# A change to a kernel

A Trainium2 kernel in Tile for eight cores. Each change is traced through the code before it is run; then its result is given, and at the end why.

## The inputs

From the reference program:

~~~python
kernel_name = 'mk_conv_preact_d2_conv_nchw32_r2_8fecf5'
~~~

The reference program's inputs, by name, type and shape, before any split over the cores:

~~~text
x: bfloat16 [8, 32, 192, 192]
L0_conv_w_off: bfloat16 [64, 32, 3, 3]
L0_conv_b_off: bfloat16 [64]
L0_conv_w_dcn: bfloat16 [32, 32, 3, 3]
L0_conv_b_dcn: bfloat16 [32]
L1_conv_w1: bfloat16 [32, 64]
L1_conv_b1: bfloat16 [64]
L1_conv_w2: bfloat16 [64, 288]
L1_conv_b2: bfloat16 [288]
~~~

## The kernel

This version passes the check below.

~~~python
import contextlib
import ml_dtypes
import numpy as np
from concourse import mybir
import concourse.bass as bass
from concourse.libnrt import PhysicalAddress, get_dma_mask_from_physical, logical_to_physical_core_id
BF = mybir.dt.bfloat16
F32 = mybir.dt.float32
A = mybir.AluOpType
AF = mybir.ActivationFunctionType
AX = mybir.AxisListType
BR = 25
W = 192
WP = 194
SHIFT = 92
CH = [(0, 5)] + [(5 + 4 * i, 4) for i in range(5)]
XG = [(2 * i, 2) for i in range(5)] + [(10, 1), (11, 1), (12, 1)]
ORDER = [5, 0, 1, 2, 3, 4]
SG = [(2 * i, 2) for i in range(10)] + [(20, 1), (21, 2), (23, 2)]
HW = W * W
def input_shard_spec():
    return {"x": (("core_a", "core_b"), None, None, None)}
def _const_tables():
    p = np.arange(128)
    ch = p % 32
    gm = (ch[:, None] // 2 == ch[None, :] // 2).astype(np.float32)
    cm = (ch[:, None] == ch[None, :]).astype(np.float32)
    ie = np.zeros((128, 2, 2, 2, 32), np.float32)
    for rt in range(2):
        for k in range(2):
            for c in range(32):
                for par in range(2):
                    ie[rt * 64 + k * 32 + c, par, k, par, c] = 1
    perm = np.zeros((128, 64), np.float32)
    for o in range(64):
        perm[o, (o % 2) * 32 + o // 2] = 1
    idn = np.zeros((128, 32), np.float32)
    for g in range(4):
        idn[g * 32:(g + 1) * 32] = np.eye(32)
    mk = np.zeros((128, 3, 2, 2, 32), np.float32)
    for rt in range(2):
        for pi in range(2):
            for c in range(32):
                for d in range(2):
                    for po in range(2):
                        rin = (-2 if d == 0 else 0) + pi
                        rout = -1 + po
                        kh = rin - rout + 1
                        if 0 <= kh < 3:
                            mk[rt * 64 + pi * 32 + c, kh, d, po, c] = 1
    cb = np.concatenate([a.reshape(128, -1) for a in (ie, perm, idn, mk)], axis=1).astype(ml_dtypes.bfloat16)
    cf = np.concatenate([gm, cm], axis=1)
    return cf, cb
def _core_tables():
    t = np.zeros((8, 128, 96), np.float32)
    p = np.arange(128)
    for pid in range(8):
        q = pid % 2
        pm = np.zeros((8, 2), np.float32)
        pm[(pid // 2) * 2:(pid // 2) * 2 + 2] = 1
        t[pid, :, 0:16] = pm.reshape(-1)
        m = np.zeros((128, 8, 2), np.float32)
        for pp in range(128):
            rt, par = pp // 64, (pp // 32) % 2
            for gi, (p0, n) in enumerate(XG):
                for k in range(2):
                    b = 2 * rt + k
                    own = []
                    for i in range(p0, p0 + n):
                        r = 2 * i + par
                        L = 25 * b + r
                        own.append(r < 25 and (L < 96 if q == 0 else L >= 4))
                    assert all(own) or not any(own)
                    m[pp, gi, k] = own[0]
        t[pid, :, 16:32] = m.reshape(128, 16)
        m = np.zeros((128, 13, 2), np.float32)
        mc = np.zeros((128, 13, 2), np.float32)
        for pp in range(128):
            b = pp // 32
            for gi, (r0, n) in enumerate(SG):
                own = [(25 * b + r < 96 if q == 0 else 25 * b + r >= 4) for r in range(r0, r0 + n)]
                assert all(own) or not any(own)
                m[pp, gi, :] = own[0]
                mc[pp, gi, :] = own[0] * n * 96
        t[pid, :, 32:58] = m.reshape(128, 26)
        t[pid, :, 58:84] = mc.reshape(128, 26)
    return t
def kernel(tc, ins, outs):
    nc = tc.nc
    x = ins["x"]
    out = outs[0]
    V, S, G, T = nc.vector, nc.scalar, nc.gpsimd, nc.tensor
    cf_np, cb_np = _const_tables()
    cf_d = nc.inline_tensor(cf_np, name="cf_tab")
    cb_d = nc.inline_tensor(cb_np, name="cb_tab")
    ct_d = nc.inline_tensor(_core_tables(), name="core_tab")
    NCB = cb_np.shape[1]
    land = nc.dram_tensor("land", [8, 32, W, W], BF)
    pid = nc.partition_id()
    R0 = (pid % 2) * SHIFT
    with contextlib.ExitStack() as es:
        const = es.enter_context(tc.tile_pool(name="const", bufs=1))
        big = es.enter_context(tc.tile_pool(name="big", bufs=1))
        big2 = es.enter_context(tc.tile_pool(name="big2", bufs=2))
        small = es.enter_context(tc.tile_pool(name="small", bufs=2))
        psO = es.enter_context(tc.tile_pool(name="psO", bufs=2, space=bass.MemoryType.PSUM))
        psS = es.enter_context(tc.tile_pool(name="psS", bufs=1, space=bass.MemoryType.PSUM))
        psC = es.enter_context(tc.tile_pool(name="psC", bufs=1, space=bass.MemoryType.PSUM))
        setup_cm = tc.tile_pool(name="setup", bufs=1)
        setup = setup_cm.__enter__()
        def psum_small():
            return psC.tile([128, 2, 512], F32, name="psc")
        xe_t = []
        def load_xe(w):
            xe = big2.tile([128, 27, W], BF, name="xe")
            xe_t.append(xe)
            for (lo, hi) in ((-1, 14), (14, 26)):
                for b in range(4):
                    a0, a1 = max(lo, 0 if b == 0 else lo), (min(hi, 25) if b == 3 else hi)
                    nc.sync.dma_start(out=xe[b * 32:(b + 1) * 32, a0 + 1:a1 + 1, :], in_=x[w][:, bass.ds(R0 + 25 * b + a0, a1 - a0), :])
        XC = {}
        for ci, (r0, n) in enumerate(CH):
            for w in range(2):
                if ci == 5 or w == 0:
                    XC[w, ci] = big.tile([128, 4, n, WP], BF, name="xc%d_%d" % (ci, w))
                else:
                    XC[w, ci] = XC[0, ci]
        def load_xw(w, ci):
            r0, n = CH[ci]
            t = XC[w, ci]
            for b in range(4):
                for d in range(3):
                    lo, hi = r0, r0 + n
                    if d == 0 and b == 0 and lo == 0:
                        lo = 1
                    if d == 2 and b == 3 and hi == 25:
                        hi = 24
                    nc.sync.dma_start(out=t[d * 32:(d + 1) * 32, b, lo - r0:hi - r0, 1:193],
                                      in_=x[w][:, bass.ds(R0 + 25 * b + lo + d - 1, hi - lo), :])
        load_xe(0)
        ct = const.tile([128, 96], F32, name="ct")
        nc.sync.dma_start(out=ct[:], in_=ct_d[bass.ds(nc.sync.partition_id(), 1)].rearrange("a p f -> (a p) f"))
        cf = const.tile([128, 256], F32, name="cf")
        nc.sync.dma_start(out=cf[:], in_=cf_d[:, :])
        cb = const.tile([128, NCB], BF, name="cb")
        nc.sync.dma_start(out=cb[:], in_=cb_d[:, :])
        wn_o = setup.tile([64, 288], BF, name="wn_o")
        nc.sync.dma_start(out=wn_o[:], in_=ins["L0_conv_w_off"].rearrange("o c a b -> o (c a b)"))
        wn_d = setup.tile([32, 288], BF, name="wn_d")
        nc.sync.dma_start(out=wn_d[:], in_=ins["L0_conv_w_dcn"].rearrange("o c a b -> o (c a b)"))
        load_xw(0, 5)
        bb = setup.tile([32, 12], BF, name="bb")
        nc.sync.dma_start(out=bb[:, 0:2], in_=ins["L0_conv_b_off"].rearrange("(c t) -> c t", t=2))
        nc.sync.dma_start(out=bb[:, 2:3], in_=ins["L0_conv_b_dcn"].rearrange("(c t) -> c t", t=1))
        nc.sync.dma_start(out=bb[:, 3:12], in_=ins["L1_conv_b2"].rearrange("(c t) -> c t", t=9))
        w1b = setup.tile([32, 64], BF, name="w1b")
        nc.sync.dma_start(out=w1b[:], in_=ins["L1_conv_w1"][:, :])
        w2b = setup.tile([64, 288], BF, name="w2b")
        nc.sync.dma_start(out=w2b[:], in_=ins["L1_conv_w2"][:, :])
        b1b = setup.tile([64, 1], BF, name="b1b")
        nc.sync.dma_start(out=b1b[:], in_=ins["L1_conv_b1"].rearrange("(p o) -> p o", o=1))
        load_xe(1)
        load_xw(0, 0)
        for ci in (1, 2, 3, 4):
            load_xw(0, ci)
        load_xw(1, 5)
        GM, CM = cf[:, 0:128], cf[:, 128:256]
        o = 0
        IE = cb[:, o:o + 256]; o += 256
        PERM = cb[0:64, o:o + 64]; o += 64
        IDN = cb[:, o:o + 32]; o += 32
        MK = cb[:, o:o + 384]; o += 384
        DXM = big.tile([128, 23, WP], BF, name="DXM")
        DXYM = big.tile([128, 22, WP], BF, name="DXYM")
        DYM = big.tile([128, 22, W], BF, name="DYM")
        D5 = [(big.tile([128, 6, WP], BF, name="DX5_%d" % w), big.tile([128, 5, WP], BF, name="DXY5_%d" % w),
               big.tile([128, 5, W], BF, name="DY5_%d" % w)) for w in range(2)]
        st_t = big.tile([128, 2, 14, WP], BF, name="S")
        x1_t = [big.tile([128, 2, 14, WP], BF, name="x1_%d" % w) for w in range(2)]
        ot = big.tile([128, 2, 2, 8, W], BF, name="ot")
        junk = big.tile([128, 9 * W], BF, name="junk")
        zt = const.tile([128, 200], BF, name="zt")
        b12 = const.tile([128, 12], F32, name="b12")
        b1f = const.tile([64, 1], F32, name="b1f")
        w1f = const.tile([32, 64], F32, name="w1f")
        w2f = const.tile([64, 9, 4, 32], BF, name="w2f")
        Wo0 = const.tile([96, 3, 64], BF, name="Wo0")
        Wd0 = const.tile([128, 2, 3, 64], BF, name="Wd0")
        msk = {"a": ct[:, 32:58].rearrange("p (g h) -> p g h", h=2), "ac": ct[:, 58:84].rearrange("p (g h) -> p g h", h=2)}
        M0, M5 = ct[:, 32:33], ct[:, 32 + 24:32 + 25]
        def act_sums(xe, a, i, r0, n):
            S.activation(out=junk[:, 0:n * W], in_=xe[:, r0 + 1:r0 + 1 + n, :].rearrange("p r w -> p (r w)"), func=AF.Identity, accum_out=a[:, 0, i:i + 1])
            S.activation(out=junk[:, 0:n * W], in_=xe[:, r0 + 1:r0 + 1 + n, :].rearrange("p r w -> p (r w)"), func=AF.Square, accum_out=a[:, 1, i:i + 1])
        MINE = []
        def stats_first(w):
            xe = xe_t[w]
            a = small.tile([128, 2, 5], F32, name="asum")
            mine = small.tile([128, 2], F32, name="mine")
            act_sums(xe, a, 0, 14, 7)
            act_sums(xe, a, 1, 21, 4)
            NG = 7
            st = small.tile([128, NG, 2, 3], F32, name="st")
            for gi, (r0, n) in enumerate(SG[:NG]):
                V.bn_stats(st[:, gi, :, :].rearrange("p a b -> p (a b)"), xe[:, r0 + 1:r0 + 1 + n, :].rearrange("p r w -> p (r w)"))
            s1 = small.tile([128, 3, NG * 2], F32, name="s1")
            mk1, mkc = msk["a"][:, 0:NG], msk["ac"][:, 0:NG]
            sv = s1[:].rearrange("p a (g h) -> p a g h", h=2)
            V.tensor_tensor(out=sv[:, 0], in0=st[:, :, :, 1], in1=mkc, op=A.mult)
            V.tensor_tensor(out=sv[:, 1], in0=sv[:, 0], in1=st[:, :, :, 1], op=A.mult)
            V.tensor_tensor(out=sv[:, 2], in0=st[:, :, :, 2], in1=mk1, op=A.mult)
            V.tensor_tensor(out=s1[:, 1, :], in0=s1[:, 1, :], in1=s1[:, 2, :], op=A.add)
            V.tensor_reduce(out=mine[:], in_=s1[:, 0:2, :], axis=AX.X, op=A.add)
            V.tensor_tensor(out=mine[:], in0=mine[:], in1=a[:, :, 0], op=A.add)
            V.scalar_tensor_tensor(out=mine[:], in0=a[:, :, 1], scalar=M5, in1=mine[:], op0=A.mult, op1=A.add)
            MINE.append(mine)
        def edge_rows(w, cp):
            xe = xe_t[w]
            cp(xe[0:32, 0, :], xe[0:32, 2, :])
            cp(xe[96:128, 26, :], xe[96:128, 24, :])
        def exchange(mine, nm):
            every = small.tile([128, 8, 2], F32, name="every" + nm, bufs=1)
            with tc.collective(replica_groups=[list(range(8))], shared_outs=[every[:]], sems=1) as cc:
                cc.remote_dma_broadcast_einops(every[:], mine[:], remote_sem=cc.sems[0], repeat="R p f -> S p R f")
                cc.wait_inc(cc.sems[0], 16, acquire=[every[:]])
            return every
        def total(every):
            tmp = small.tile([128, 8, 2], F32, name="ex_tmp")
            V.tensor_tensor(out=tmp[:], in0=every[:], in1=ct[:, 0:16].rearrange("p (r f) -> p r f", f=2), op=A.mult)
            tot = small.tile([128, 2], F32, name="ex_tot")
            V.tensor_reduce(out=tot[:], in_=tmp[:].rearrange("p r f -> p f r"), axis=AX.X, op=A.add)
            return tot
        I32 = mybir.dt.int32
        def moments(pg, n):
            me = small.tile([128, 2], F32, name="me")
            V.tensor_scalar(out=me[:], in0=pg, scalar1=1.0 / n, scalar2=None, op0=A.mult)
            nm2 = small.tile([128, 1], F32, name="nm2")
            V.scalar_tensor_tensor(out=nm2[:], in0=me[:, 0:1], scalar=me[:, 0:1], in1=me[:, 1:2], op0=A.mult, op1=A.subtract)
            var = small.tile([128, 1], F32, name="var")
            V.tensor_scalar(out=var[:], in0=nm2[:], scalar1=-1.0, scalar2=1e-5, op0=A.mult, op1=A.add)
            rstd = small.tile([128, 1], F32, name="rstd")
            V.tensor_scalar(out=rstd[:].bitcast(I32), in0=var[:].bitcast(I32), scalar1=1, scalar2=None, op0=A.logical_shift_right)
            V.tensor_scalar(out=rstd[:].bitcast(I32), in0=rstd[:].bitcast(I32), scalar1=-1, scalar2=0x5F3759DF, op0=A.mult, op1=A.add)
            nt = small.tile([128, 1], F32, name="nt")
            for _ in range(3):
                V.tensor_scalar(out=nt[:], in0=rstd[:], scalar1=var[:, 0:1], scalar2=rstd[:, 0:1], op0=A.mult, op1=A.mult)
                V.tensor_scalar(out=nt[:], in0=nt[:], scalar1=-0.5, scalar2=1.5, op0=A.mult, op1=A.add)
                V.tensor_scalar(out=rstd[:], in0=rstd[:], scalar1=nt[:, 0:1], scalar2=None, op0=A.mult)
            mb = small.tile([128, 1], BF, name="mb")
            S.copy(mb[:], me[:, 0:1])
            mf = small.tile([128, 1], F32, name="mf")
            S.copy(mf[:], mb[:])
            return me, rstd, mb, mf
        def fill(eng, dst, val, shape):
            p0, p1 = shape[0]
            f = shape[1]
            if f[0] == 2:
                src = zt[p0:p1, 0:f[1]]
            else:
                src = zt[p0:p1, 0:f[1] * f[2]].rearrange("p (a b) -> p a b", b=f[2])
            if eng is S:
                S.activation(out=dst, in_=src, func=AF.Identity, bias=val[p0:p1, 0:1], scale=1.0)
            else:
                eng.tensor_scalar(out=dst, in0=src, scalar1=val[p0:p1, 0:1], scalar2=None, op0=A.add)
        NORM = {}
        def fold_first(w, tot):
            pg = psum_small()
            T.matmul(pg[:, 0, 0:2], lhsT=GM, rhs=tot[:], start=True, stop=True)
            yield
            me, rstd, mb, mf = moments(pg[:, 0, 0:2], 2.0 * HW)
            Wo = small.tile([96, 3, 64], BF, name="Wo")
            V.tensor_scalar(out=Wo[:], in0=Wo0[:], scalar1=rstd[0:96, 0:1], scalar2=None, op0=A.mult)
            Wd = small.tile([128, 2, 3, 64], BF, name="Wd")
            V.tensor_scalar(out=Wd[:], in0=Wd0[:], scalar1=rstd[:, 0:1], scalar2=None, op0=A.mult)
            yield
            pb = psum_small()
            for b in range(4):
                for xy in range(2):
                    for kw in range(3):
                        T.matmul(pb[b * 32:(b + 1) * 32, 0, xy:xy + 1], lhsT=Wo[:, kw, xy * 32:(xy + 1) * 32], rhs=mb[0:96, :], start=kw == 0, stop=kw == 2)
            for rt in range(2):
                for i in range(6):
                    T.matmul(pb[rt * 64:(rt + 1) * 64, 1, 0:1], lhsT=Wd[0:64, i // 3, i % 3, :], rhs=mb[0:64, :], start=i == 0, stop=i == 5)
            yield
            bo = small.tile([128, 2], F32, name="bo")
            V.tensor_tensor(out=bo[:], in0=b12[:, 0:2], in1=pb[:, 0, 0:2], op=A.subtract)
            V.tensor_scalar(out=bo[:], in0=bo[:], scalar1=0.5, scalar2=None, op0=A.mult)
            bd = small.tile([128, 1], F32, name="bd")
            V.tensor_tensor(out=bd[:], in0=b12[:, 2:3], in1=pb[:, 1, 0:1], op=A.subtract)
            NORM[w] = (Wo, Wd, bo, bd, mf)
        def pads_x(w, ci, E=G):
            mf = NORM[w][4]
            r0, n = CH[ci]
            t = XC[w, ci]
            fill(E, t[0:96, :, :, 0:194:193].rearrange("p a b c -> p (a b) c"), mf, ((0, 96), (3, 4 * n, 2)))
            if ci == 0:
                fill(E, t[0:32, 0, 0, :], mf, ((0, 32), (2, WP)))
            if ci == 5:
                fill(E, t[64:96, 3, n - 1, :], mf, ((64, 96), (2, WP)))
        def pads_s(w):
            mf = NORM[w][4]
            fill(G, st_t[:, :, :, 0:194:193].rearrange("p a b c -> p (a b) c"), mf, ((0, 128), (3, 28, 2)))
        def dtiles(w, ci):
            if ci == 5:
                dx, dxy, dy = D5[w]
                return dx, dxy, dy, 20, 21
            return DXM, DXYM, DYM, -1, 0
        def diffs(w, ci, E):
            r0, n = CH[ci]
            dx, dxy, dy, bx, by = dtiles(w, ci)
            xe = xe_t[w]
            lo = {0: -1, 5: 20}.get(ci, r0 + 1)
            lo2 = {0: 0, 5: 21}.get(ci, r0 + 1)
            hi = r0 + n + 1
            E.tensor_tensor(out=dx[:, lo - bx:hi - bx, 2:193], in0=xe[:, lo + 1:hi + 1, 0:191], in1=xe[:, lo + 1:hi + 1, 1:192], op=A.subtract)
            E.tensor_scalar(out=dx[:, lo - bx:hi - bx, 1:194:192], in0=dx[:, lo - bx:hi - bx, 2:193:190], scalar1=-1.0, scalar2=None, op0=A.mult)
            E.tensor_tensor(out=dxy[:, lo2 - by:hi - by, 1:194], in0=dx[:, lo2 - 1 - bx:hi - 1 - bx, 1:194], in1=dx[:, lo2 - bx:hi - bx, 1:194], op=A.subtract)
            E.tensor_tensor(out=dy[:, lo2 - by:hi - by, :], in0=xe[:, lo2:hi, :], in1=xe[:, lo2 + 1:hi + 1, :], op=A.subtract)
        def offsets(w, ci):
            Wo, Wd, bo, bd, mf = NORM[w]
            r0, n = CH[ci]
            th = [chk.tile([128, 2, 5 * W], BF, name="P2", bufs=3), chk.tile([128, 2, 5 * W], BF, name="Y2", bufs=3)]
            t = XC[w, ci]
            for xy in range(2):
                for (a0, m) in ([(0, 4)] if n == 4 else [(0, 1), (1, 4)]):
                    po = psO.tile([128, 2, 512], F32, name="po")
                    for h0 in range(0, m, 2):
                        hn = min(2, m - h0)
                        for kw in range(3):
                            for b in range(4):
                                T.matmul(po[b * 32:(b + 1) * 32, h0 // 2, 0:hn * W], lhsT=Wo[:, kw, xy * 32:(xy + 1) * 32],
                                         rhs=t[0:96, b, a0 + h0:a0 + h0 + hn, kw:kw + W], start=kw == 0, stop=kw == 2)
                    o0 = a0 * W
                    if m == 1:
                        S.activation(out=th[xy][:, 0, o0:o0 + W], in_=po[:, 0, 0:W], func=AF.Tanh, bias=bo[:, xy:xy + 1], scale=0.5)
                    else:
                        S.activation(out=th[xy][:, 0, o0:o0 + 4 * W].rearrange("p (a b) -> p a b", a=2), in_=po[:, :, 0:2 * W], func=AF.Tanh, bias=bo[:, xy:xy + 1], scale=0.5)
            return th
        def v3(ap):
            return ap.rearrange("p (r w) -> p r w", w=W)
        def sample(w, ci, th):
            r0, n = CH[ci]
            N = n * W
            dx, dxy, dy, bx, by = dtiles(w, ci)
            rx, ry = r0 - bx, r0 - by
            P2, Y2 = th
            for D2 in th:
                V.tensor_scalar(out=D2[:, 1, 0:N], in0=D2[:, 0, 0:N], scalar1=0.5, scalar2=0.0, op0=A.mult, op1=A.min)
                V.tensor_scalar(out=D2[:, 0, 0:N], in0=D2[:, 0, 0:N], scalar1=0.5, scalar2=0.0, op0=A.mult, op1=A.max)
            a = chk.tile([128, 2, 5 * W], BF, name="a", bufs=1)
            G.tensor_tensor(out=v3(a[:, 1, 0:N]), in0=v3(P2[:, 1, 0:N]), in1=dx[:, rx:rx + n, 2:194], op=A.mult)
            g = chk.tile([128, 2, 2, 5 * W], BF, name="g", bufs=1)
            for rs in range(2):
                for s in range(2):
                    V.tensor_tensor(out=v3(g[:, rs, s, 0:N]), in0=v3(P2[:, s, 0:N]), in1=dxy[:, ry + rs:ry + rs + n, 1 + s:193 + s], op=A.mult)
            yield
            V.tensor_tensor(out=g[:, :, 0, 0:N], in0=g[:, :, 0, 0:N], in1=g[:, :, 1, 0:N], op=A.add)
            for rs in range(2):
                V.tensor_tensor(out=g[:, rs, 0, 0:N], in0=g[:, rs, 0, 0:N], in1=dy[:, ry + rs:ry + rs + n, :].rearrange("p r w -> p (r w)"), op=A.add)
            V.tensor_tensor(out=v3(a[:, 0, 0:N]), in0=v3(P2[:, 0, 0:N]), in1=dx[:, rx:rx + n, 1:193], op=A.mult)
            b = chk.tile([128, 2, 5 * W], BF, name="b", bufs=1)
            V.tensor_tensor(out=b[:, :, 0:N], in0=g[:, :, 0, 0:N], in1=Y2[:, :, 0:N], op=A.mult)
            yield a, b
        def gather(w, ci, a, b):
            xe = xe_t[w]
            r0, n = CH[ci]
            groups = [(r0, 0, 2 * ci + 1)] if ci else [(-1, -1, 0), (1, 1, 1)]
            for (ro, l0, pr) in groups:
                single = ro < 0
                ps = psum_small() if single else psS.tile([128, 2, 512], F32, name="pss")
                cols = W if single else 2 * W
                terms = [None, a[:, 0], a[:, 1], b[:, 0], b[:, 1]]
                pars = (0,) if single else (0, 1)
                seq = [(t, par) for t in terms for par in pars]
                for si, (t, par) in enumerate(seq):
                    for rt in range(2):
                        sl = slice(rt * 64, (rt + 1) * 64)
                        lr = l0 + (1 - par)
                        if t is None:
                            gr = ro + (1 - par) + 1
                            rhs = xe[sl, gr:gr + (1 if single else 3):(1 if single else 2), :]
                        else:
                            rhs = t[sl, :].rearrange("p (r w) -> p r w", w=W)[:, lr:lr + (1 if single else 3):(1 if single else 2), :]
                        T.matmul(ps[:, rt, 0:cols], lhsT=IE[sl, par * 128:(par + 1) * 128], rhs=rhs, start=si == 0, stop=si == len(seq) - 1)
                if single:
                    S.copy(st_t[:, :, 0, 1:193], ps[:, :, 0:W])
                else:
                    S.copy(st_t[:, :, pr:pr + 2, 1:193], ps[:, :, 0:2 * W].rearrange("p a (r w) -> p a r w", w=W))
        def halos(w):
            mf = NORM[w][4]
            cp = G.tensor_copy
            cp(st_t[32:64, :, 13, 1:193], st_t[64:96, :, 0, 1:193])
            cp(st_t[96:128, 0, 13, 1:193], st_t[0:32, 1, 0, 1:193])
            cp(st_t[0:32, :, 13, 1:193], st_t[96:128, :, 1, 1:193])
            cp(st_t[64:96, 0, 13, 1:193], st_t[32:64, 1, 1, 1:193])
            fill(G, st_t[64:128, 1, 13, :], mf, ((64, 128), (2, WP)))
            cp = S.copy
            cp(st_t[96:128, :, 0, 1:193], st_t[0:32, :, 12, 1:193])
            cp(st_t[32:64, 1, 0, 1:193], st_t[64:96, 0, 12, 1:193])
            fill(S, st_t[32:64, 0, 0, :], mf, ((32, 64), (2, WP)))
        ACC = {}
        def conv2(w, gi, pool=None):
            Wo, Wd, bo, bd, mf = NORM[w]
            x1 = x1_t[w]
            acc = ACC[w]
            p0, n = XG[gi]
            pc = psC.tile([128, 2, 512], F32, name="psc") if pool is None else psO.tile([128, 2, 512], F32, name="po")
            t = XC[w, min(p0 // 2, 5)]
            q0 = CH[min(p0 // 2, 5)][0]
            for par in ((1, 0) if p0 == 12 else (0,)):
                for k in (1, 0):
                    for rt in range(2):
                        b = 2 * rt + k
                        if p0 < 12:
                            for pr in range(2):
                                sl = 2 * p0 + pr + 1 - q0
                                T.matmul(pc[rt * 64 + pr * 32:rt * 64 + pr * 32 + 32, k, 0:n * W], lhsT=IDN[0:32, :], rhs=t[0:32, b, sl:sl + 2 * n - 1:2, 1:193], start=True, stop=False)
                        else:
                            g = 32 + 32 * par
                            T.matmul(pc[rt * 64 + par * 32:rt * 64 + par * 32 + 32, k, 0:W], lhsT=IDN[g:g + 32, :], rhs=t[g:g + 32, b, 24 - q0, 1:193], start=True, stop=False)
            for d in range(2):
                for kw in range(3):
                    for k in range(2):
                        for rt in range(2):
                            T.matmul(pc[rt * 64:(rt + 1) * 64, k, 0:n * W], lhsT=Wd[k * 64:(k + 1) * 64, d, kw, :],
                                     rhs=st_t[k * 64:(k + 1) * 64, rt, p0 + d:p0 + d + n, kw:kw + W], start=False, stop=d == 1 and kw == 2)
            for ks in ([slice(0, 2)] if 1 <= gi <= 4 else [slice(0, 1), slice(1, 2)]):
                nk, k = ks.stop - ks.start, ks.start
                S.activation(out=x1[:, ks, p0 + 1:p0 + 1 + n, 1:193], in_=pc[:, ks, 0:n * W].rearrange("p k (r w) -> p k r w", w=W), func=AF.Identity, bias=bd[:, 0:1], scale=1.0, accum_out=acc[:, 0, gi, k:k + 1])
                S.activation(out=junk[:, 0:nk * n * W].rearrange("p (k f) -> p k f", k=nk), in_=pc[:, ks, 0:n * W], func=AF.Square, bias=bd[:, 0:1], scale=1.0, accum_out=acc[:, 1, gi, k:k + 1])
        AFTER = {5: [6], 0: [0, 7], 1: [1], 2: [2], 3: [3], 4: [4, 5]}
        KER = {}
        CC = []
        every_b = const.tile([128, 8, 2], F32, name="every_b")
        def dynamic(w):
            x1, acc = x1_t[w], ACC[w]
            m2 = small.tile([128, 2, 16], F32, name="m2")
            V.tensor_tensor(out=m2[:], in0=acc[:].rearrange("p s g k -> p s (g k)"), in1=ct[:, None, 16:32].broadcast_to([128, 2, 16]), op=A.mult)
            mine2 = small.tile([128, 2], F32, name="mine2")
            V.tensor_reduce(out=mine2[:], in_=m2[:], axis=AX.X, op=A.add)
            if w == 0:
                every = exchange(mine2, "b0")
            else:
                every = every_b
                CC[0].remote_dma_broadcast_einops(every[:], mine2[:], remote_sem=CC[0].sems[4], repeat="R p f -> S p R f")
                CC[0].wait_inc(CC[0].sems[4], 16, acquire=[every[:]])
            S.copy(x1[32:64, 1, 0, 1:193], x1[0:32, 0, 13, 1:193])
            S.copy(x1[96:128, 1, 0, 1:193], x1[64:96, 0, 13, 1:193])
            S.copy(x1[96:128, 0, 0, 1:193], x1[0:32, 1, 13, 1:193])
            yield
            tot = total(every)
            pg = psum_small()
            T.matmul(pg[:, 0, 0:2], lhsT=GM, rhs=tot[:], start=True, stop=True)
            T.matmul(pg[:, 0, 2:3], lhsT=CM, rhs=tot[:, 0:1], start=True, stop=True)
            yield
            chm = small.tile([128, 1], F32, name="chm")
            V.tensor_scalar(out=chm[:], in0=pg[:, 0, 2:3], scalar1=1.0 / HW, scalar2=None, op0=A.mult)
            me, rstd, mb, mf = moments(pg[:, 0, 0:2], 2.0 * HW)
            pooled = small.tile([128, 1], F32, name="pooled")
            V.tensor_scalar(out=pooled[:], in0=chm[:], scalar1=me[:, 0:1], scalar2=rstd[:, 0:1], op0=A.subtract, op1=A.mult)
            ph = psum_small()
            T.matmul(ph[0:64, 0, 0:1], lhsT=w1f[:], rhs=pooled[0:32, :], start=True, stop=True)
            fill(S, x1[:, :, :, 0:194:193].rearrange("p a b c -> p (a b) c"), mf, ((0, 128), (3, 28, 2)))
            fill(S, x1[32:64, 0, 0, :], mf, ((32, 64), (2, WP)))
            fill(S, x1[96:128, 1, 13, :], mf, ((96, 128), (2, WP)))
            yield
            hdn = small.tile([64, 1], BF, name="hdn")
            V.tensor_scalar(out=hdn[:], in0=ph[0:64, 0, 0:1], scalar1=b1f[:, 0:1], scalar2=0.0, op0=A.add, op1=A.max)
            pk = psum_small()
            for t in range(9):
                T.matmul(pk[:, 0, t:t + 1], lhsT=w2f[:, t, :, :].rearrange("h g c -> h (g c)"), rhs=hdn[:], start=True, stop=True)
            yield
            ks = small.tile([128, 9], F32, name="ks")
            V.tensor_tensor(out=ks[:], in0=pk[:, 0, 0:9], in1=b12[:, 3:12], op=A.add)
            V.tensor_scalar(out=ks[:], in0=ks[:], scalar1=rstd[:, 0:1], scalar2=None, op0=A.mult)
            ksum = small.tile([128, 1], F32, name="ksum")
            V.tensor_reduce(out=ksum[:], in_=ks[:], axis=AX.X, op=A.add)
            bw = small.tile([128, 1], F32, name="bw")
            V.tensor_scalar(out=bw[:], in0=ksum[:], scalar1=mf[:, 0:1], scalar2=-1.0, op0=A.mult, op1=A.mult)
            V.tensor_scalar(out=ks[:, 4:5], in0=ks[:, 4:5], scalar1=1.0, scalar2=None, op0=A.add)
            Ww = small.tile([128, 2, 3, 64], BF, name="Ww")
            MK3 = MK.rearrange("p (h d o) -> p h d o", h=3, d=2)
            tw = small.tile([128, 2, 64], F32, name="tw")
            for kw in range(3):
                V.tensor_scalar(out=tw[:], in0=MK3[:, 0], scalar1=ks[:, kw:kw + 1], scalar2=None, op0=A.mult)
                V.scalar_tensor_tensor(out=tw[:], in0=MK3[:, 1], scalar=ks[:, 3 + kw:4 + kw], in1=tw[:], op0=A.mult, op1=A.add)
                V.scalar_tensor_tensor(out=Ww[:, :, kw, :], in0=MK3[:, 2], scalar=ks[:, 6 + kw:7 + kw], in1=tw[:], op0=A.mult, op1=A.add)
            KER[w] = (Ww, bw)
        def depthwise(w, k, i0, eng):
            Ww, bw = KER[w]
            x1 = x1_t[w]
            for po in range(2):
                pc = psO.tile([128, 2, 512], F32, name="po")
                for d in range(2):
                    for kw in range(3):
                        for t in range(4):
                            for rt in range(2):
                                j = 3 * t + i0 + d
                                T.matmul(pc[t * 32:(t + 1) * 32, rt, 0:2 * W], lhsT=Ww[rt * 64:(rt + 1) * 64, d, kw, po * 32:(po + 1) * 32],
                                         rhs=x1[rt * 64:(rt + 1) * 64, k, j:j + 2, kw:kw + W], start=d == 0 and kw == 0, stop=d == 1 and kw == 2)
                ov = ot[:, k, :, 2 * i0 + po:2 * i0 + po + 3:2, :]
                iv = pc[:, :, 0:2 * W].rearrange("p a (r w) -> p a r w", w=W)
                if eng is S or po == 0:
                    S.activation(out=ov, in_=iv, func=AF.Identity, bias=bw[:, 0:1], scale=1.0)
                else:
                    V.tensor_scalar(out=ov, in0=iv, scalar1=bw[:, 0:1], scalar2=None, op0=A.add)
        def pieces(q, k):
            res = []
            for rt in range(2):
                b = 2 * rt + k
                for t in range(4):
                    lo, hi = 6 * t, 6 * t + (7 if t == 3 else 6)
                    if q == 0 and b == 3:
                        hi = min(hi, 21)
                    if q == 1 and b == 0:
                        lo = max(lo, 4)
                    if lo < hi:
                        res.append((b, t * 32, rt, lo, hi - lo, lo + 1 - 6 * t))
            return res
        def dst_of(base, img, q, pc):
            b, p0, rt, lo, n, sl = pc
            r = SHIFT * q + 25 * b + lo
            return base[img][:, r:r + n, :].rearrange("c r w -> c (r w)")
        def src_of(pc):
            b, p0, rt, lo, n, sl = pc
            return ot[p0:p0 + 32, b % 2, rt, sl:sl + n, :].rearrange("p r w -> p (r w)")
        def send(w, k):
            cc = CC[0]
            for arm in tc.SwitchCoreId([mybir.EngineType.Pool, mybir.EngineType.SP], n=128):
                rank = arm.logical % 8
                if rank != 0:
                    dp = logical_to_physical_core_id(arm.logical - rank, arm.node_id_4, trn_type="TRN2")
                    pa = PhysicalAddress.from_phys(dp, node_id=arm.node_id_4)
                    mask = get_dma_mask_from_physical(arm.pa.phys, dp)
                    for pcx in pieces(rank % 2, k):
                        cc.remote_dma(dst_of(land, 2 * (rank // 2) + w, rank % 2, pcx), src_of(pcx), remote_sem=cc.sems[2 * w + k], pid=pa.pnc, routing_id=pa.rid, dma_engine_mask=mask)
                else:
                    cc.wait_entry_barrier(synchronizes=[land[:]])
                    for pcx in pieces(0, k):
                        nc.sync.dma_start(out=dst_of(out, w, 0, pcx), in_=src_of(pcx))
        def store(w, k):
            cc = CC[0]
            for arm in tc.SwitchCoreId([mybir.EngineType.Pool, mybir.EngineType.SP], n=128):
                rank = arm.logical % 8
                if rank == 0:
                    tot_inc = 0
                    for r in range(1, 8):
                        sp = logical_to_physical_core_id(arm.logical + r, arm.node_id_4, trn_type="TRN2")
                        tot_inc += bin(get_dma_mask_from_physical(sp, arm.pa.phys)).count("1") * len(pieces(r % 2, k))
                    cc.wait_inc(cc.sems[2 * w + k], tot_inc, acquire=[land[:]])
                    for r in range(1, 8):
                        im, q = 2 * (r // 2) + w, r % 2
                        for b in (k, 2 + k):
                            lo, hi = (4 if q == 1 and b == 0 else 0), (21 if q == 0 and b == 3 else 25)
                            r0 = SHIFT * q + 25 * b
                            nc.sync.dma_start(out=out[im][:, r0 + lo:r0 + hi, :], in_=land[im][:, r0 + lo:r0 + hi, :])
        ET = mybir.EngineType
        with tc.manual_schedule(engines={ET.PE, ET.Activation, ET.DVE, ET.Pool}):
            V.memset(zt[:], 0.0)
            S.activation(out=junk[:, 0:8], in_=zt[:, 0:8], func=AF.Tanh)
            G.memset(Wd0[:], 0.0)
            stats_first(0)
            mine = MINE[0]
            edge_rows(0, S.copy)
            every = exchange(mine, "a0")
            for w in range(2):
                ACC[w] = small.tile([128, 2, 8, 2], F32, name="acc")
                G.memset(ACC[w][:], 0.0)
                G.memset(x1_t[w][0:32, :, 0, :], 0.0)
                G.memset(x1_t[w][64:96, :, 0, :], 0.0)
            diffs(0, 5, V)
            diffs(0, 0, V)
            b12b = setup.tile([32, 12], F32, name="b12b")
            won = setup.tile([64, 9, 32], BF, name="won")
            S.copy(won[:], wn_o[:].rearrange("o (c t) -> o t c", t=9))
            wdn = setup.tile([32, 9, 4, 32], BF, name="wdn")
            for g in range(4):
                S.copy(wdn[:, :, g, :], wn_d[:].rearrange("o (c t) -> o t c", t=9))
            pw = psO.tile([128, 2, 512], F32, name="po")
            for kh in range(3):
                for kw in range(3):
                    T.matmul(pw[kh * 32:(kh + 1) * 32, 0, kw * 64:(kw + 1) * 64], lhsT=won[:, kh * 3 + kw, :], rhs=PERM, start=True, stop=True)
            S.copy(Wo0[:], pw[0:96, 0, 0:192].rearrange("p (k o) -> p k o", k=3))
            pw2 = psO.tile([128, 2, 512], F32, name="po")
            for t in range(9):
                T.matmul(pw2[:, 0, t * 32:(t + 1) * 32], lhsT=wdn[:, t, :, :].rearrange("o g c -> o (g c)"), rhs=IDN[0:32, :], start=True, stop=True)
            WT = pw2[:, 0, 0:288].rearrange("p (a b o) -> p a b o", a=3, b=3)
            for g in range(4):
                for (pin, d, po, kh) in ((0, 0, 0, 1), (0, 0, 1, 0), (1, 0, 0, 0), (0, 1, 1, 2), (1, 1, 0, 2), (1, 1, 1, 1)):
                    if pin == g % 2:
                        S.copy(Wd0[g * 32:(g + 1) * 32, d, :, po * 32:(po + 1) * 32], WT[g * 32:(g + 1) * 32, kh, :, :])
            S.copy(b12b[:], bb[:])
            S.copy(b1f[:], b1b[:])
            S.copy(w1f[:], w1b[:])
            stats_first(1)
            tot = total(every)
            ff = fold_first(0, tot)
            next(ff)
            pbb = psO.tile([128, 2, 512], F32, name="po")
            T.matmul(pbb[:, 0, 0:12], lhsT=CM[0:32, :], rhs=b12b[:], start=True, stop=True)
            S.copy(b12[:], pbb[:, 0, 0:12])
            for _ in ff:
                pass
            pads_x(0, 5, S)
            pads_x(0, 0, S)
            for g in range(4):
                G.tensor_copy(w2f[:, :, g, :], w2b[:].rearrange("h (c t) -> h t c", t=9))
            setup_cm.__exit__(None, None, None)
            chk = es.enter_context(tc.tile_pool(name="chk", bufs=2))
            diffs(0, 1, G)
            pads_s(0)
            pads_x(0, 1)
            edge_rows(1, G.tensor_copy)
            steps = [(w, ci) for w in range(2) for ci in ORDER]
            ths = {}
            for st_ in steps[:2]:
                ths[st_] = offsets(*st_)
            def norm_b():
                every = exchange(MINE[1], "a1")
                yield
                yield
                tot = total(every)
                ff = fold_first(1, tot)
                next(ff)
                yield
                next(ff)
                yield
                for _ in ff:
                    pass
                pads_x(1, 5)
            def tail_a():
                for _ in dynamic(0):
                    yield
                yield
                es.enter_context(open_cc())
                depthwise(0, 0, 0, S)
                yield
                depthwise(0, 0, 2, S)
                send(0, 0)
                yield
                depthwise(0, 1, 0, S)
                yield
                depthwise(0, 1, 2, S)
                send(0, 1)
                yield
                store(0, 0)
                store(0, 1)
            @contextlib.contextmanager
            def open_cc():
                with tc.collective(replica_groups=[list(range(8))], shared_outs=[land[:], every_b[:]], sems=5) as cc:
                    CC.append(cc)
                    yield
            side, pend = [], []
            def slot():
                for g in list(side):
                    try:
                        next(g)
                        break
                    except StopIteration:
                        side.remove(g)
            for i, (w, ci) in enumerate(steps):
                if i == 0:
                    side.append(norm_b())
                if i == 6:
                    pads_s(1)
                sm = sample(w, ci, ths[w, ci])
                next(sm)
                slot()
                if i + 2 < len(steps):
                    nw, nci = steps[i + 2]
                    ths[nw, nci] = offsets(nw, nci)
                if i >= 1:
                    pw_, pci = steps[i - 1]
                    for z, gi in enumerate(AFTER[pci] if i != 6 else []):
                        conv2(pw_, gi, psO if z else None)
                    if pw_ == 0 and pci != 5:
                        load_xw(1, pci)
                a, b = next(sm)
                gather(w, ci, a, b)
                if i <= 2:
                    diffs(0, 2 + i, G)
                    pads_x(0, 2 + i)
                elif i <= 8:
                    diffs(1, ORDER[i - 3], G)
                if 3 <= i <= 7:
                    pend.append(ORDER[i - 2])
                if ci == 0:
                    halos(w)
                if i == 5:
                    for gi in AFTER[ci]:
                        conv2(w, gi, psO)
                if i == 6:
                    side.append(tail_a())
                slot()
                while pend and 1 in NORM:
                    pads_x(1, pend.pop(0))
            for gi in AFTER[steps[-1][1]]:
                conv2(1, gi, psO)
            for g in side:
                for _ in g:
                    pass
            for _ in dynamic(1):
                pass
            for k in range(2):
                depthwise(1, k, 0, V)
                depthwise(1, k, 2, V)
                send(1, k)
            for k in range(2):
                store(1, k)
~~~

## The check

Each version is built for the chip and then run in the instruction-level simulator with its race detector on. The run must end, and the outputs must be finite and agree with the reference within bounds. A version can fail by a data race, a semaphore race, a deadlock, NaN or inf, wrong values, a read of memory that it has not written, or a refusal by the build. The simulator fills memory that was never written with NaN and refuses most reads of bytes that still belong to an earlier tile. Tile gives a tile its slot at its first write; tiles of one tag take their slots in the order in which the code first writes them, while other ready work may be reordered; a deadlock over slots is found when the kernel is built. The race detector takes semaphore waits and drains, with what follows from them, as order. Queue order serves between TensorE's matmuls and transposes, except in the row-tile case below; on another engine it does not order a compute instruction's write after an earlier compute instruction's read, whatever the distance. It also counts as data races, when nothing orders them, two engines on one PSUM bank and 32-partition quadrant, reads included; two matmuls from different row tiles of one tiling mode into one bank and quadrant; and two Pool instructions in which different Q7 cores both read or both write the same 16 partitions, the cores being counted from each operand's start partition. A wait on an engine's compute instruction covers its earlier compute instructions. Most reads of SBUF or PSUM bytes last written under another tensor's name are refused, padding included.

## Change 1, to the kernel above

~~~diff
--- before.py
+++ after.py
@@ -103,8 +103,7 @@
         big = es.enter_context(tc.tile_pool(name="big", bufs=1))
         big2 = es.enter_context(tc.tile_pool(name="big2", bufs=2))
         small = es.enter_context(tc.tile_pool(name="small", bufs=2))
-        psO = es.enter_context(tc.tile_pool(name="psO", bufs=2, space=bass.MemoryType.PSUM))
-        psS = es.enter_context(tc.tile_pool(name="psS", bufs=1, space=bass.MemoryType.PSUM))
+        psO = es.enter_context(tc.tile_pool(name="psO", bufs=3, space=bass.MemoryType.PSUM))
         psC = es.enter_context(tc.tile_pool(name="psC", bufs=1, space=bass.MemoryType.PSUM))
         setup_cm = tc.tile_pool(name="setup", bufs=1)
         setup = setup_cm.__enter__()
@@ -159,8 +158,8 @@
         nc.sync.dma_start(out=w2b[:], in_=ins["L1_conv_w2"][:, :])
         b1b = setup.tile([64, 1], BF, name="b1b")
         nc.sync.dma_start(out=b1b[:], in_=ins["L1_conv_b1"].rearrange("(p o) -> p o", o=1))
+        load_xw(0, 0)
         load_xe(1)
-        load_xw(0, 0)
         for ci in (1, 2, 3, 4):
             load_xw(0, ci)
         load_xw(1, 5)
@@ -363,28 +362,31 @@
         def gather(w, ci, a, b):
             xe = xe_t[w]
             r0, n = CH[ci]
-            groups = [(r0, 0, 2 * ci + 1)] if ci else [(-1, -1, 0), (1, 1, 1)]
-            for (ro, l0, pr) in groups:
-                single = ro < 0
-                ps = psum_small() if single else psS.tile([128, 2, 512], F32, name="pss")
-                cols = W if single else 2 * W
-                terms = [None, a[:, 0], a[:, 1], b[:, 0], b[:, 1]]
-                pars = (0,) if single else (0, 1)
-                seq = [(t, par) for t in terms for par in pars]
-                for si, (t, par) in enumerate(seq):
-                    for rt in range(2):
-                        sl = slice(rt * 64, (rt + 1) * 64)
-                        lr = l0 + (1 - par)
-                        if t is None:
-                            gr = ro + (1 - par) + 1
-                            rhs = xe[sl, gr:gr + (1 if single else 3):(1 if single else 2), :]
-                        else:
-                            rhs = t[sl, :].rearrange("p (r w) -> p r w", w=W)[:, lr:lr + (1 if single else 3):(1 if single else 2), :]
-                        T.matmul(ps[:, rt, 0:cols], lhsT=IE[sl, par * 128:(par + 1) * 128], rhs=rhs, start=si == 0, stop=si == len(seq) - 1)
-                if single:
-                    S.copy(st_t[:, :, 0, 1:193], ps[:, :, 0:W])
-                else:
-                    S.copy(st_t[:, :, pr:pr + 2, 1:193], ps[:, :, 0:2 * W].rearrange("p a (r w) -> p a r w", w=W))
+            terms = [None, a[:, 0], a[:, 1], b[:, 0], b[:, 1]]
+            def move(pt, rt, k, par, l, si):
+                q = 2 * rt + k
+                t = terms[si]
+                rhs = xe[q * 32:q * 32 + 32, r0 + l + 1, :] if t is None else t[q * 32:q * 32 + 32, l * W:(l + 1) * W]
+                c = k * 64 + par * 32
+                T.matmul(pt[c:c + 32, rt, 0:W], lhsT=IDN[q * 32:q * 32 + 32, :], rhs=rhs, start=si == 0, stop=si == 4)
+            if ci == 0:
+                pt = psum_small()
+                for ph in range(2):
+                    for si in range(5):
+                        for rt in range(2):
+                            move(pt, rt, rt ^ ph, 0, 0, si)
+                S.copy(st_t[:, :, 0, 1:193], pt[:, :, 0:W])
+            l0 = 1 if ci == 0 else 0
+            pr = (r0 + l0 + 1) // 2
+            tl = [psO.tile([128, 2, 512], F32, name="po") for _ in range(2)]
+            for ph in range(2):
+                for si in range(5):
+                    for z in ((0, 1) if ph == 0 else (1, 0)):
+                        for rt in range(2):
+                            for par in range(2):
+                                move(tl[z ^ ph], rt, rt ^ z, par, l0 + 2 * (z ^ ph) + 1 - par, si)
+            for z in range(2):
+                S.copy(st_t[:, :, pr + z, 1:193], tl[z][:, :, 0:W])
         def halos(w):
             mf = NORM[w][4]
             cp = G.tensor_copy
@@ -412,8 +414,19 @@
                         b = 2 * rt + k
                         if p0 < 12:
                             for pr in range(2):
-                                sl = 2 * p0 + pr + 1 - q0
-                                T.matmul(pc[rt * 64 + pr * 32:rt * 64 + pr * 32 + 32, k, 0:n * W], lhsT=IDN[0:32, :], rhs=t[0:32, b, sl:sl + 2 * n - 1:2, 1:193], start=True, stop=False)
+                                c = rt * 64 + pr * 32
+                                row = 2 * p0 + pr
+                                if k == 1:
+                                    sl = row + 1 - q0
+                                    T.matmul(pc[c:c + 32, 1, 0:n * W], lhsT=IDN[0:32, :], rhs=t[0:32, b, sl:sl + 2 * n - 1:2, 1:193], start=True, stop=False)
+                                elif row >= q0:
+                                    sl = row - q0
+                                    T.matmul(pc[c:c + 32, 0, 0:n * W], lhsT=IDN[32:64, :], rhs=t[32:64, b, sl:sl + 2 * n - 1:2, 1:193], start=True, stop=False)
+                                else:
+                                    tp = XC[w, (p0 - 1) // 2]
+                                    T.matmul(pc[c:c + 32, 0, 0:W], lhsT=IDN[32:64, :], rhs=tp[32:64, b, 3, 1:193], start=True, stop=False)
+                                    if n == 2:
+                                        T.matmul(pc[c:c + 32, 0, W:2 * W], lhsT=IDN[32:64, :], rhs=t[32:64, b, 1, 1:193], start=False, stop=False, skip_group_check=True)
                         else:
                             g = 32 + 32 * par
                             T.matmul(pc[rt * 64 + par * 32:rt * 64 + par * 32 + 32, k, 0:W], lhsT=IDN[g:g + 32, :], rhs=t[g:g + 32, b, 24 - q0, 1:193], start=True, stop=False)
@@ -552,7 +565,8 @@
                         for b in (k, 2 + k):
                             lo, hi = (4 if q == 1 and b == 0 else 0), (21 if q == 0 and b == 3 else 25)
                             r0 = SHIFT * q + 25 * b
-                            nc.sync.dma_start(out=out[im][:, r0 + lo:r0 + hi, :], in_=land[im][:, r0 + lo:r0 + hi, :])
+                            for c0, c1 in ((0, 11), (11, 22), (22, 32)):
+                                nc.sync.dma_start(out=out[im][c0:c1, r0 + lo:r0 + hi, :], in_=land[im][c0:c1, r0 + lo:r0 + hi, :])
         ET = mybir.EngineType
         with tc.manual_schedule(engines={ET.PE, ET.Activation, ET.DVE, ET.Pool}):
             V.memset(zt[:], 0.0)
@@ -591,7 +605,6 @@
             S.copy(b12b[:], bb[:])
             S.copy(b1f[:], b1b[:])
             S.copy(w1f[:], w1b[:])
-            stats_first(1)
             tot = total(every)
             ff = fold_first(0, tot)
             next(ff)
@@ -614,6 +627,7 @@
             ths = {}
             for st_ in steps[:2]:
                 ths[st_] = offsets(*st_)
+            stats_first(1)
             def norm_b():
                 every = exchange(MINE[1], "a1")
                 yield
@@ -672,8 +686,8 @@
                     pw_, pci = steps[i - 1]
                     for z, gi in enumerate(AFTER[pci] if i != 6 else []):
                         conv2(pw_, gi, psO if z else None)
-                    if pw_ == 0 and pci != 5:
-                        load_xw(1, pci)
+                    for c in {3: [0], 4: [1], 5: [2], 6: [3, 4]}.get(i, []):
+                        load_xw(1, c)
                 a, b = next(sm)
                 gather(w, ci, a, b)
                 if i <= 2:
@@ -681,8 +695,7 @@
                     pads_x(0, 2 + i)
                 elif i <= 8:
                     diffs(1, ORDER[i - 3], G)
-                if 3 <= i <= 7:
-                    pend.append(ORDER[i - 2])
+                pend += {4: [0], 5: [1], 6: [2], 7: [3, 4]}.get(i, [])
                 if ci == 0:
                     halos(w)
                 if i == 5:
~~~

### Trace

1. Hunks in order.
 - Pools: psS (1 buffer) is removed; psO goes from 2 to 3 buffers.
 - Loads: `load_xw(0, 0)` is placed ahead of `load_xe(1)`.
 - `gather`: 64-row IE matmuls become 32-row IDN moves. It now uses one "psc" tile `pt` for ci 0 and two "po" tiles `tl`, copied into `st_t`.
 - `conv2`: the residual for k = 0 is read from partitions 32:64 of XC, in part from the previous chunk's tile `tp`.
 - `store`: each output DMA is split over channels 0:11, 11:22 and 22:32.
 - `stats_first(1)` moves after the first two `offsets` calls.
 - `load_xw(1, c)` and the `pend` list get new step tables.

2. PSUM space. A `[128, 2, 512]` F32 tile is 4 KiB per partition, two banks. Three psO buffers take 6 banks and psC takes 2, which gives 8 of 8. Within `gather`, two po tiles are live at once and three slots exist. The copies that follow on ScalarE free both, so no cycle over slots appears.

3. Load order. Both loads write their own tiles, and their consumers wait for them through Tile. This closes.

4. Row tiles in `gather`. Do two row tiles meet in one bank and quadrant? `q = 2 * rt + k`, `c = k * 64 + par * 32`, bank rt. For tl[0], phase 0 has (rt 0, k 0, q 0) and (rt 1, k 1, q 3); phase 1 has (rt 0, k 1, q 1) and (rt 1, k 0, q 2). Bank 0 quadrants 0 and 1 come only from q 0, and quadrants 2 and 3 only from q 1. Bank 1 takes q 2 and q 3 in the same manner. Each quadrant has one row tile, so no collision there.

5. Accumulation in `gather`. Each (bank, quadrant) has one group of five, `start=si == 0`. The Trainium skill's PSUM page says that a first matmul clears bits over its bank and the quadrants it writes, so groups in other quadrants are untouched.

6. Row mapping for tl. The old code put local row l0 + 1 - par, step 2, into pairs pr and pr+1. The new code uses `l0 + 2 * (z ^ ph) + 1 - par`. For ci = 1, r0 = 5 and pr = 3, as `2 * ci + 1` gave. For ci = 0, l0 = 1 and pr = 1. For ci = 5, r0 = 21 and pr = 11. All agree, and all four quadrants of both banks are written before the copies.

7. The single pair for ci = 0. The calls are `move(pt, rt, rt ^ ph, 0, 0, si)`, so par is always 0 and c is k·64. Trips: ph 0 writes quadrant 0 of bank 0 (k 0) and quadrant 2 of bank 1 (k 1); ph 1 writes quadrant 2 of bank 0 and quadrant 0 of bank 1. Partitions 32:64 and 96:128 are written in neither bank. The reader is `S.copy(st_t[:, :, 0, 1:193], pt[:, :, 0:W])`, all 128 partitions. The removed code had `lhsT=IE[sl, par * 128:(par + 1) * 128]`, 128 output columns, which put zeros in the par 1 quadrants.

8. What lies in those bytes? ci = 0 is step i = 1. Before its `gather`, the loop runs `conv2(pw_, gi, psO if z else None)` for pci = 5, with AFTER[5] = [6] and z = 0, so it takes a psC tile. XG[6] = (11, 1), and its Wd matmuls write `pc[rt * 64:(rt + 1) * 64, k, 0:n * W]`, columns 0:192 of all quadrants and both banks. psC has one slot, so `pt` sits on those bytes. Partitions 32:64 and 96:128 still belong to that earlier tile when ScalarE reads them through `pt`.

9. Do later writes save it? `halos` rewrites `st_t[32:64, :, 0]` and `st_t[96:128, :, 0]`, so the copied values would be dead. The read itself still takes place at step 1, on every schedule and core, and the check refuses such a read.

10. `conv2`, k = 0. XC partitions 32:64 (d = 1) hold image row r0 + index. For p0 = 0, row 0 gives sl 0, which is right. For p0 = 2, t is chunk 1 and q0 = 5; pr = 0 gives row 4 < 5, and `tp = XC[w, (p0 - 1) // 2]` is chunk 0, read at index 3. Chunk 0 has five rows, 0 to 4, so index 3 is row 3 where row 4 is needed. The old line read d = 0 at index 0, row 4. For p0 = 4, tp is chunk 1, index 3 is row 8, right. For p0 = 10, tp is chunk 4, index 3 is row 20, right. So pair 2's residual is finite but wrong, a second certain fault that would show in the outputs.

11. The `start=False` second half in `conv2`: the first matmul cleared the bank's bits in that quadrant, so columns W:2W overwrite. Correct. The 32-row residual matmuls and the 64-row Wd matmuls are of different tiling modes.

12. Reloads. `load_xw(1, 0)` comes at i = 3, after conv2 of chunk 1 (which reads tp = chunk 0). `load_xw(1, 1)` at i = 4 follows conv2 of chunk 2. Chunks 3 and 4 load at i = 6, after the i = 5 conv2 calls. `norm_b` finishes in the first slot of i = 2, so the pads of chunk 0 run at i = 4, ahead of `offsets(1, 0)` at i = 5; chunks 3 and 4 are padded at i = 7, ahead of i = 8 and 9.

13. `stats_first(1)` still precedes `exchange(MINE[1], "a1")`. The `store` split covers 0:32 without gap or overlap, under the same acquire of land.

14. Two certain faults stand. The read in step 7 comes at step i = 1 and halts the run there; the wrong residual row would show only at the final comparison. The forecast is a refused read of another tile's PSUM bytes, with wrong values behind it.

Verdict before the run: it reads memory that it has not written, or goes out of bounds (chance of passing: 3 in 100).

### Result

The version read memory that it had not written, or went out of bounds.

~~~text
concourse.bass_interp.WorkerFailure: Worker process crashed during simulation: 1 (exit code 1), 2 (exit code 1), 3 (exit code 1), 4 (exit code 1), 5 (exit code 1), 6 (exit code 1), 7 (exit code 1), 8 (exit code 1)
Worker 1 raised RuntimeError: Attempt to read data for psum tensor psc_905 (id: 20) accessed memory that's potentially conflicting with
- psc_862 (line 408, id: 19)
(The other workers' errors are in this exception's `raised`, and on stderr.)
~~~

## Trying a fix

Step 7 found this: psc_905 is `pt`, whose partitions 32:64 and 96:128 are unwritten; psc_862, line 408, is the `pc` tile of `conv2` from step 8. The copy must read only written quadrants; `halos` supplies the others (step 9). Step 10's wrong index 3 is mended too.

~~~diff
--- before.py
+++ after.py
@@ -376,5 +376,6 @@
                         for rt in range(2):
                             move(pt, rt, rt ^ ph, 0, 0, si)
-                S.copy(st_t[:, :, 0, 1:193], pt[:, :, 0:W])
+                for c in (0, 64):
+                    S.copy(st_t[c:c + 32, :, 0, 1:193], pt[c:c + 32, :, 0:W])
             l0 = 1 if ci == 0 else 0
             pr = (r0 + l0 + 1) // 2
@@ -425,5 +426,5 @@
                                 else:
                                     tp = XC[w, (p0 - 1) // 2]
-                                    T.matmul(pc[c:c + 32, 0, 0:W], lhsT=IDN[32:64, :], rhs=tp[32:64, b, 3, 1:193], start=True, stop=False)
+                                    T.matmul(pc[c:c + 32, 0, 0:W], lhsT=IDN[32:64, :], rhs=tp[32:64, b, CH[(p0 - 1) // 2][1] - 1, 1:193], start=True, stop=False)
                                     if n == 2:
                                         T.matmul(pc[c:c + 32, 0, W:2 * W], lhsT=IDN[32:64, :], rhs=t[32:64, b, 1, 1:193], start=False, stop=False, skip_group_check=True)
~~~

Partitions 0:32 and 64:96 of `pt` are written in both banks, and `halos` writes slot 0 of the other two quadrants before any `conv2` reads it. The row index becomes 4 for chunk 0 and stays 3 for chunks 1 to 4. No tile or space is added. What remains is code that the halt hid: the `start=False` second half in `conv2`, the reloads at steps 3 to 6 and the split stores. All trace clean, so a pass is likely. Chance of passing: 82 in 100.

The patched version stopped with an error in the simulator.

~~~text
concourse.bass_interp.WorkerFailure: Worker process crashed during simulation: 1 (exit code 1), 2 (exit code 1), 3 (exit code 1), 4 (exit code 1), 5 (exit code 1), 6 (exit code 1), 7 (exit code 1), 8 (exit code 1)
Worker 1 raised RuntimeError: I-1406: start=False matmul into psc_1395 outside an open accumulation group in that PSUM bank (none started, already stopped, or the data belongs to another group): missing start=True?
(The other workers' errors are in this exception's `raised`, and on stderr.)
~~~

### A second try, on top of the first

The first fault is gone; the error for `pt` no longer shows, and another one shows behind it. The message names a `start=False` matmul into psc_1395. The likely place is `conv2` for p0 = 2 at step i = 3, the first psC tile to meet `row < q0` with n = 2. There the change opens the group with `start=True` on columns 0:W only; W:2W gets a `start=False` matmul with `skip_group_check=True`. The Wd matmuls then write 0:2W without that flag, so W:2W lies in no open group. Step 11 looked at the written-bits only. A second `start=True` would clear the first half's bits. One opening matmul over all n * W columns would do. Row q0 - 1 is index 0 of `t[0:32]`, so that source supplies it; other k = 0 rows keep partitions 32:64.

~~~diff
--- before.py
+++ after.py
@@ -418,15 +418,10 @@
                                 c = rt * 64 + pr * 32
                                 row = 2 * p0 + pr
-                                if k == 1:
+                                if k == 1 or row < q0:
                                     sl = row + 1 - q0
-                                    T.matmul(pc[c:c + 32, 1, 0:n * W], lhsT=IDN[0:32, :], rhs=t[0:32, b, sl:sl + 2 * n - 1:2, 1:193], start=True, stop=False)
-                                elif row >= q0:
+                                    T.matmul(pc[c:c + 32, k, 0:n * W], lhsT=IDN[0:32, :], rhs=t[0:32, b, sl:sl + 2 * n - 1:2, 1:193], start=True, stop=False)
+                                else:
                                     sl = row - q0
                                     T.matmul(pc[c:c + 32, 0, 0:n * W], lhsT=IDN[32:64, :], rhs=t[32:64, b, sl:sl + 2 * n - 1:2, 1:193], start=True, stop=False)
-                                else:
-                                    tp = XC[w, (p0 - 1) // 2]
-                                    T.matmul(pc[c:c + 32, 0, 0:W], lhsT=IDN[32:64, :], rhs=tp[32:64, b, CH[(p0 - 1) // 2][1] - 1, 1:193], start=True, stop=False)
-                                    if n == 2:
-                                        T.matmul(pc[c:c + 32, 0, W:2 * W], lhsT=IDN[32:64, :], rhs=t[32:64, b, 1, 1:193], start=False, stop=False, skip_group_check=True)
                         else:
                             g = 32 + 32 * par
~~~

Every residual group now opens over all the columns that its Wd matmuls write, and no group check is skipped. Index 0 of `t[0:32]` is row q0 - 1, the source that the passing kernel used. Each bank and quadrant still sees one 32-row tile: rows 0:32 or 32:64, never both. The previous chunk is no longer read, so the reloads gain slack. The later steps, the reload order and the split stores have not yet run to the end; they trace clean. Chance of passing: 86 in 100.

The patched version passed the check.

The second run confirms the two patches together; neither was run on a chip. They cure the refused read and close the group over all its columns. Given up: partitions 32:64 as source for row q0 - 1 and, where n is 2, for row q0 + 1. "other k = 0 rows keep partitions 32:64" is therefore false for row q0 + 1: the opening matmul has the stride 2 and reads it from index 2 of `t[0:32]`. The index mend was deleted before any comparison. "rows 0:32 or 32:64, never both" is false for p0 = 12: par 1 uses 64:96, alone in its quadrant.

## Why change 1 failed

A tile in a reused slot does not own bytes that its own writers leave out, and the check's rule, borne out by the first message, refuses most reads of them, this ScalarE copy's included. Before the change the 128 output columns of IE wrote each quadrant.

The second fault is a rule of the simulator: a `start=False` matmul without `skip_group_check=True` must fall in an open accumulation group. That here the group covered only the columns its opening matmul wrote, the `start=False` second half having `skip_group_check=True`, is a reading of the second message that the passing run fits. The old line opened all n * W columns at once. By step 11's reading of the written-bits, the split opening would give the same sums; the bits do not satisfy the group check.

On a chip the stale values would only pass into row 0 of `st_t` at partitions 32:64 and 96:128, and `halos` overwrites columns 1:193 of exactly those before `conv2` uses them. By the code, this read harms nothing there; only the checker objects.

The trace in hindsight. The forecast was right about the read. Steps 7 and 8 decided it and hold: unwritten quadrants in `pt`, in a one-slot pool.

Step 10's second fault is real in the code, but no run showed it: the first stopped at the read, and the next try had already mended the index. The patched version no longer reads the previous chunk there.

Step 11 holds for the written-bits, but its "Correct" left out the simulator's group check, which stopped the first try. Step 14's count of two certain faults was therefore one short.

To carry over. When a wide matmul is replaced by narrower ones in a reused PSUM slot, list which partitions and columns of each bank the new ones write. Compare them with the span of the copy that reads the tile, and with the columns that later `start=False` matmuls add to.
